# Reordering of the decay-weighted score products within the vector engine's per-chunk schedule of the attention stage

A Trainium2 kernel in raw Bass, reviewed for correctness before it was run.

## The reference

~~~python
import numpy as np
import jax
import jax.numpy as jnp
def _softmax(x, axis=-1):
    return jax.nn.softmax(x, axis=axis)
def _gelu(x):
    return jax.nn.gelu(x, approximate=True)
def _silu(x):
    return jax.nn.silu(x)
def _sigmoid(x):
    return jax.nn.sigmoid(x)
def _layernorm(x, axis=-1, eps=1e-05):
    m = jnp.mean(x, axis=axis, keepdims=True)
    v = jnp.var(x, axis=axis, keepdims=True)
    return (x - m) / jnp.sqrt(v + eps)
def _scatter_add(tgt, idx, src, axis=0):
    return tgt.at[idx].add(src)
def _segment_sum(src, seg, n):
    return jax.ops.segment_sum(src, seg, n)
kernel_name = 'mk_seq_preln_d1_jaxref_r8_90a8a0'
def setup_inputs(seed: int=0):
    np.random.seed(seed)
    _w = jnp.asarray
    def _L0_attn_setup():
        import jax, jax.numpy as jnp
        import numpy as np
        from jax import lax
        H, KVH, D, CHUNK = (32, 8, 128, 128)
        ROPE_THETA = 10000.0
        RMS_EPS = 1e-05
        def _rope_tables(L):
            inv_freq = 1.0 / ROPE_THETA ** (jnp.arange(0, D, 2, dtype=jnp.float32) / D)
            ang = jnp.arange(L, dtype=jnp.float32)[:, None] * inv_freq
            cos = jnp.concatenate([jnp.cos(ang), jnp.cos(ang)], axis=-1)[:, None, :]
            sin = jnp.concatenate([jnp.sin(ang), jnp.sin(ang)], axis=-1)[:, None, :]
            return (cos, sin)
        def _apply_rope(x, cos, sin):
            half = D // 2
            rot = jnp.concatenate([-x[..., half:], x[..., :half]], axis=-1)
            return x * cos + rot * sin
        key = jax.random.key(seed)
        ks = jax.random.split(key, 10)
        B, L, HID = (1, 512, 512)
        s = lambda fan: 1.0 / np.sqrt(fan)
        return {'hidden_states': jax.random.normal(ks[0], (B, L, HID), jnp.float32), 'Wq': jax.random.normal(ks[1], (H * D, HID), jnp.float32) * s(HID), 'Wk': jax.random.normal(ks[2], (KVH * D, HID), jnp.float32) * s(HID), 'Wv': jax.random.normal(ks[3], (KVH * D, HID), jnp.float32) * s(HID), 'Wo': jax.random.normal(ks[4], (HID, H * D), jnp.float32) * s(H * D), 'Wg': jax.random.normal(ks[5], (H * D, HID), jnp.float32) * (s(HID) * 2 ** (-2.5)), 'Win': jax.random.normal(ks[6], (H, HID), jnp.float32) * s(HID), 'dt_bias': jnp.zeros((H,), jnp.float32), 'A_log_bias': jnp.log(jax.random.uniform(ks[7], (H,), jnp.float32, 1.0, 16.0)), 'gnorm_w': jnp.ones((D,), jnp.float32)}
    _L0_attn_in = _L0_attn_setup()
    def _L0_ffn_setup():
        import jax, jax.numpy as jnp
        import numpy as np
        import math
        E, DK, R = (8, 32, 16)
        SCALING = 16.0 / 16.0
        key = jax.random.key(seed)
        ks = jax.random.split(key, 7)
        Bt, S, Din, Dout = (4, 256, 512, 512)
        x = jax.random.normal(ks[0], (Bt, S, Din), jnp.float32)
        W = jax.random.normal(ks[1], (Dout, Din), jnp.float32) * 0.02
        b = jnp.zeros((Dout,), jnp.float32)
        Wq = jax.random.normal(ks[2], (E * DK, Din), jnp.float32) * 0.02
        Wk = jax.random.normal(ks[3], (E * DK, Din), jnp.float32) * 0.02
        A = jax.random.normal(ks[4], (E, R, Din), jnp.float32) * 0.02
        Bm = jax.random.normal(ks[5], (E, Dout, R), jnp.float32) * 0.02
        return {'x': x, 'W': W, 'b': b, 'Wq': Wq, 'Wk': Wk, 'A': A, 'Bm': Bm}
    _L0_ffn_in = _L0_ffn_setup()
    _d = {'L0_attn_hidden_states': _L0_attn_in['hidden_states'], 'L0_attn_Wq': _L0_attn_in['Wq'], 'L0_attn_Wk': _L0_attn_in['Wk'], 'L0_attn_Wv': _L0_attn_in['Wv'], 'L0_attn_Wo': _L0_attn_in['Wo'], 'L0_attn_Wg': _L0_attn_in['Wg'], 'L0_attn_Win': _L0_attn_in['Win'], 'L0_attn_dt_bias': _L0_attn_in['dt_bias'], 'L0_attn_A_log_bias': _L0_attn_in['A_log_bias'], 'L0_attn_gnorm_w': _L0_attn_in['gnorm_w'], 'L0_ffn_W': _L0_ffn_in['W'], 'L0_ffn_b': _L0_ffn_in['b'], 'L0_ffn_Wq': _L0_ffn_in['Wq'], 'L0_ffn_Wk': _L0_ffn_in['Wk'], 'L0_ffn_A': _L0_ffn_in['A'], 'L0_ffn_Bm': _L0_ffn_in['Bm']}
    _x0 = _d['L0_attn_hidden_states']
    _d['L0_attn_hidden_states'] = jax.random.normal(jax.random.fold_in(jax.random.key(seed), 1), (4, 512, 512), dtype=_x0.dtype)
    del _x0
    return _d
def reference(L0_attn_hidden_states, L0_attn_Wq, L0_attn_Wk, L0_attn_Wv, L0_attn_Wo, L0_attn_Wg, L0_attn_Win, L0_attn_dt_bias, L0_attn_A_log_bias, L0_attn_gnorm_w, L0_ffn_W, L0_ffn_b, L0_ffn_Wq, L0_ffn_Wk, L0_ffn_A, L0_ffn_Bm):
    def _L0_attn_ref(hidden_states, Wq, Wk, Wv, Wo, Wg, Win, dt_bias, A_log_bias, gnorm_w):
        import jax, jax.numpy as jnp
        import numpy as np
        from jax import lax
        H, KVH, D, CHUNK = (32, 8, 128, 128)
        ROPE_THETA = 10000.0
        RMS_EPS = 1e-05
        def _rope_tables(L):
            inv_freq = 1.0 / ROPE_THETA ** (jnp.arange(0, D, 2, dtype=jnp.float32) / D)
            ang = jnp.arange(L, dtype=jnp.float32)[:, None] * inv_freq
            cos = jnp.concatenate([jnp.cos(ang), jnp.cos(ang)], axis=-1)[:, None, :]
            sin = jnp.concatenate([jnp.sin(ang), jnp.sin(ang)], axis=-1)[:, None, :]
            return (cos, sin)
        def _apply_rope(x, cos, sin):
            half = D // 2
            rot = jnp.concatenate([-x[..., half:], x[..., :half]], axis=-1)
            return x * cos + rot * sin
        B, L, HID = hidden_states.shape
        NC = L // CHUNK
        q = (hidden_states @ Wq.T).reshape(B, L, H, D)
        k = (hidden_states @ Wk.T).reshape(B, L, KVH, D)
        v = (hidden_states @ Wv.T).reshape(B, L, KVH, D)
        cos, sin = _rope_tables(L)
        q = _apply_rope(q, cos, sin)
        k = _apply_rope(k, cos, sin)
        k = jnp.repeat(k, H // KVH, axis=2)
        v = jnp.repeat(v, H // KVH, axis=2)
        dt = jax.nn.softplus(hidden_states @ Win.T + dt_bias)
        A = -jnp.exp(A_log_bias)
        g = dt * A
        def chunked(t):
            return t.transpose(0, 2, 1, 3).reshape(B, H, NC, CHUNK, D)
        qc, kc = (chunked(q), chunked(k))
        xc = chunked(v * dt[..., None])
        gc = g.transpose(0, 2, 1).reshape(B, H, NC, CHUNK)
        G = jnp.cumsum(gc, axis=-1)
        scores = jnp.einsum('bhnid,bhnjd->bhnij', qc, kc)
        idx = jnp.arange(CHUNK)
        causal = idx[:, None] >= idx[None, :]
        decay = jnp.where(causal, jnp.exp(G[..., :, None] - G[..., None, :]), 0.0)
        y_intra = jnp.einsum('bhnij,bhnjd->bhnid', scores * decay, xc)
        Glast = G[..., -1:]
        k_dec = kc * jnp.exp(Glast - G)[..., None]
        cstates = jnp.einsum('bhnjd,bhnje->bhnde', k_dec, xc)
        chunk_decay = jnp.exp(G[..., -1])
        def step(state, inp):
            dec, cs = inp
            return (state * dec + cs, state)
        init = jnp.zeros((B, H, D, D), hidden_states.dtype)
        _, prev = lax.scan(step, init, (chunk_decay.transpose(2, 0, 1)[..., None, None], cstates.transpose(2, 0, 1, 3, 4)))
        prev = prev.transpose(1, 2, 0, 3, 4)
        y_inter = jnp.einsum('bhnid,bhnde->bhnie', qc * jnp.exp(G)[..., None], prev)
        y = (y_intra + y_inter).reshape(B, H, L, D).transpose(0, 2, 1, 3)
        rms = jnp.sqrt(jnp.mean(jnp.square(y), axis=-1, keepdims=True) + RMS_EPS)
        y = y / rms * gnorm_w
        gate = (hidden_states @ Wg.T).reshape(B, L, H, D)
        y = y * (gate * jax.nn.sigmoid(gate))
        return y.reshape(B, L, H * D) @ Wo.T
    def _L0_ffn_ref(x, W, b, Wq, Wk, A, Bm):
        import jax, jax.numpy as jnp
        import numpy as np
        import math
        E, DK, R = (8, 32, 16)
        SCALING = 16.0 / 16.0
        Bt, S, Din = x.shape
        result = jnp.einsum('bsi,oi->bso', x, W) + b
        q = jnp.einsum('bsi,ni->bsn', x, Wq).reshape(Bt, S, E, DK)
        k = jnp.einsum('bsi,ni->bsn', x, Wk).reshape(Bt, S, E, DK)
        scores = jnp.einsum('bsed,bsed->bse', q, k) / math.sqrt(DK)
        w = jax.nn.softmax(scores, axis=-1)
        h = jnp.einsum('bsi,eri->bser', x, A)
        combined = jnp.einsum('bse,bser,eor->bso', w, h, Bm) * SCALING
        return result + combined
    x = L0_attn_hidden_states
    x = x + _L0_attn_ref(_layernorm(x, axis=-1), L0_attn_Wq, L0_attn_Wk, L0_attn_Wv, L0_attn_Wo, L0_attn_Wg, L0_attn_Win, L0_attn_dt_bias, L0_attn_A_log_bias, L0_attn_gnorm_w)
    x = x + _L0_ffn_ref(_layernorm(x, axis=-1), L0_ffn_W, L0_ffn_b, L0_ffn_Wq, L0_ffn_Wk, L0_ffn_A, L0_ffn_Bm)
    return x
_drawn_inputs = setup_inputs
def setup_inputs(seed=0):
    import zlib
    import numpy as np
    out = dict(_drawn_inputs(seed))
    spreads = {'L0_attn_dt_bias': (0.0, 0.8), 'L0_attn_gnorm_w': (1.0, 0.6), 'L0_ffn_b': (0.0, 0.1)}
    factors = {'L0_ffn_Wq': 8.0, 'L0_ffn_Wk': 8.0, 'L0_ffn_A': 4.894, 'L0_ffn_Bm': 4.896}
    for name, (base, spread) in spreads.items():
        noise = np.random.default_rng([zlib.crc32(name.encode()), seed]).standard_normal(out[name].shape)
        drawn = base * np.exp(spread * noise) if base else spread * noise
        out[name] = jnp.asarray(drawn.astype(out[name].dtype))
    for name, factor in factors.items():
        out[name] = (out[name] * factor).astype(out[name].dtype)
    return out
~~~

## The kernel before

This version passed the check below.

Parts that the change does not touch are left out, as marked.

~~~python
from contextlib import ExitStack
import numpy as np
import concourse.bass as bass
from concourse import mybir
ALU = mybir.AluOpType
ACT = mybir.ActivationFunctionType
AX = mybir.AxisListType
F32 = mybir.dt.float32
F32R = mybir.dt.float32r
P = 128
B, L, HID = 4, 512, 512
H, KVH, D = 32, 8, 128
C = 128
HG = H // KVH
NC = L // C
KT = HID // P
NT = B * NC
GW = HG * D
EPS = 1e-5
E, DK, R = 8, 32, 16
UNITS = 10
FIRST_UNITS = 6
ROPED = 1 + HG
TAB = 4
T_DT, T_NEGG, T_EXPG, T_W = range(TAB)
# ... lines 26 to 36 left out
def norm_stage(nc, io, keep):
# ... lines 38 to 40 left out
    with ExitStack() as ctx:
        def sb(name, shape, dt=F32):
            return ctx.enter_context(nc.sbuf_tensor(name, shape, dt))
        def pb(name, shape):
            return ctx.enter_context(nc.psum_tensor(name, shape, F32))
        def sem(name):
            return ctx.enter_context(nc.semaphore(name))
# ... lines 48 to 241 left out
def attention_stage(nc, io, keep):
    shared, tab, ident, g_dram, z_dram = (keep[k] for k in ("shared", "tab", "ident", "g_dram", "z_dram"))
    with ExitStack() as ctx:
        def sb(name, shape, dt=F32):
            return ctx.enter_context(nc.sbuf_tensor(name, shape, dt))
        def pb(name):
            return ctx.enter_context(nc.psum_tensor(name, [P, HG, P], F32))
        def sem(name):
            return ctx.enter_context(nc.semaphore(name))
# ... lines 251 to 301 left out
        GATE_UNIT, K_UNIT, V_UNIT, Q_UNIT = (0, 3, 5, 7), 1, 2, (4, 6, 8, 9)
# ... lines 303 to 400 left out
                      for kt in range(KT)]).then_inc(unit_done, 1)
            def next_unit(g, b, n, at):
                if not ahead(n):
                    return
                u = unit(n, at)
                wait_ge(pe, unit_free, u - 1)
                if b == B - 1 and at == K_UNIT:
                    pe.wait_ge(kv_split, g + 1)
                if b == B - 1 and at == Q_UNIT[0]:
                    pe.wait_ge(q_split, g + 1)
                w, w0 = (wkv, 0) if at == K_UNIT else (wkv, D) if at == V_UNIT else (wq, Q_UNIT.index(at) * D)
                project(w, w0, (b + 1) % B, bank(n, b, at))
            def v_turn(n):
                pe.wait_ge(v_set, n + 1)
                wait_ge(pe, tok_saved, 2 * n)
                for c in range(NC):
                    t = pe.transpose(p_tok[:, c, :], v_t[:, c * C:(c + 1) * C], ident[:, :])
                t.then_inc(tok_done, 1)
            def k_turn(n, b):
                pe.wait_ge(roped, ROPED * n + 1)
                pe.wait_ge(tok_saved, 2 * n + 1)
                for c in range(NC - 1):
                    t = pe.transpose(p_tok[:, c, :], k[:, b % 2, c * C:(c + 1) * C], ident[:, :])
                t.then_inc(tok_done, 1)
            def scores(n, b, c):
                if c == 0:
                    pe.wait_ge(roped, ROPED * (n + 1))
                wait_ge(pe, probs_set, NC * n + c)
                if c == 0:
                    pe.matmul(p_score[:, :, :], k[:, b % 2, c * C:(c + 1) * C], q[b % 2][:, :, c * C:(c + 1) * C],
                              start=True, stop=True).then_inc(score_done, 1)
                else:
                    pe.wait_ge(qk_lo_set, 3 * n + c)
                    wide(p_score[:, :, :], [([w[:, :] for w in k_part], [w[:, :, :] for w in q_part])]).then_inc(score_done, 1)
            def chunk_state(n, c):
                pe.wait_ge(xw_set, 3 * n + c + 1)
                if c == 0:
                    pe.wait_ge(tok_saved, 2 * n + 2)
                wait_ge(pe, state_set, 3 * n + c)
                pe.matmul(p_cst[:, :, :], k_tok[:, c, :], xw[:, c % 2, :, :], start=True, stop=True).then_inc(cst_done, 1)
            def inter(n, b, c):
                wait_ge(pe, state_set, 3 * n + c)
                wait_ge(pe, yint_set, 3 * n + c - 1)
                for h in range(HG):
                    mm = pe.matmul(p_inter[:, h, :], q[b % 2][:, h, c * C:(c + 1) * C], state[:, c % 2, h, :],
                                   start=True, stop=True)
                mm.then_inc(inter_done, 1)
            def intra(n, c):
                m = NC * n + c
                pe.wait_ge(probs_set, m + 1)
                pe.wait_ge(xc_set, m + 1)
                wait_ge(pe, y_set, m)
                for h in range(HG):
                    mm = pe.matmul(p_intra[:, h, :], probs[:, c % 2, h, :], xc[:, c % 2, h, :], start=True, stop=True)
                mm.then_inc(intra_done, 1)
            def z_turn(n, c):
                m = NC * n + c
                pe.wait_ge(z_set, m + 1)
                wait_ge(pe, zt_saved, m)
                for h in range(HG):
                    t = pe.transpose(p_zt[:, h, :], z[:, h, :], ident[:, :])
                t.then_inc(zt_done, 1)
            def first():
                project(wkv, 0, 0, p_proj[0])
                project(wkv, D, 0, p_proj[1])
                for h in range(HG):
                    pe.wait_ge(unit_free, h + 1)
                    project(wq, h * D, 0, p_proj[h % 2])
                v_turn(0)
                k_turn(0, 0)
            def step(g, b, n):
                gates(g, b, n, 0)
                if has_last(n):
                    z_turn(n - 1, 3)
                next_unit(g, b, n, K_UNIT)
                scores(n, b, 0)
                chunk_state(n, 0)
                next_unit(g, b, n, V_UNIT)
                intra(n, 0)
                for c in (1, 2):
                    scores(n, b, c)
                    gates(g, b, n, c)
                    chunk_state(n, c)
                    inter(n, b, c)
                    next_unit(g, b, n, Q_UNIT[c - 1])
                    intra(n, c)
                    z_turn(n, c - 1)
                scores(n, b, 3)
                if ahead(n):
                    v_turn(n + 1)
                gates(g, b, n, 3)
                if ahead(n):
                    k_turn(n + 1, b + 1)
                inter(n, b, 3)
                intra(n, 3)
                z_turn(n, 2)
                next_unit(g, b, n, Q_UNIT[2])
                next_unit(g, b, n, Q_UNIT[3])
            steps(pe, first, step)
            z_turn(B * KVH - 1, 3)
        @block.vector
        def _(dve):
            def split(w, pieces, hi_sem, done, g):
                for j, i in enumerate(pieces):
                    dve.wait_ge(hi_sem, len(pieces) * g + (j + 1 - len(pieces)))
                    lo = dve.tensor_tensor(dst(w[1], i), part(w_raw, i), dst(w[0], i).bitcast(F32), ALU.subtract)
                lo.then_inc(done, 1)
            def g_low(g, i):
                dve.wait_ge(g_hi, 2 * g - 2 + i)
                dve.tensor_tensor(dst(wg[1], i), part(w_raw, i), dst(wg[0], i).bitcast(F32), ALU.subtract).then_inc(g_split, 1)
            def rotate(bank_, r, n, b):
                s, half = (b + r) % 2, D // 2
                x = bank_[:, :, :].rearrange("p h t -> p (h t)")
                wait_ge(dve, roped, ROPED * n + r - 1)
                dve.tensor_tensor(rope_a[:, s, :], x, cos[:, :], ALU.mult)
                dve.tensor_tensor(rope_b[0:half, s, :], x[half:D, :], sin[0:half, :], ALU.mult)
                dve.tensor_tensor(rope_b[half:D, s, :], x[0:half, :], sin[half:D, :], ALU.mult).then_inc(rope_terms, 1)
            def rotate_next(g, b, n, at, r):
                if not ahead(n):
                    return
                u = unit(n, at)
                dve.wait_ge(unit_done, u + 1)
                rotate(bank(n, b, at), r, n + 1, b + 1)
                dve.wait_ge(rope_terms, ROPED * (n + 1) + r + 1)
                dve.sem_inc(unit_free, 1)
            def first():
                dve.memset(mhalf[:, :], -0.5).then_inc(const_set, 1)
                dve.memset(eps4[:, :], 4.0 * EPS).then_inc(const_set, 1)
                dve.wait_ge(tab_in, 32)
                for j in range(FIRST_UNITS):
                    dve.wait_ge(unit_done, j + 1)
                    if j == 1:
                        dve.tensor_copy(v_t[:, :], p_proj[1][:, :, :].rearrange("p h t -> p (h t)")).then_inc(v_set, 1)
                        dve.wait_ge(v_set, 1)
                    else:
                        r = 0 if j == 0 else j - 1
                        rotate(p_proj[j % 2], r, 0, 0)
                        dve.wait_ge(rope_terms, r + 1)
                    dve.sem_inc(unit_free, 1)
            def make_gate(g, b, n, c):
                m, u = NC * n + c, unit(n, GATE_UNIT[c])
                dve.wait_ge(tanh_set, m + 1)
                dve.scalar_tensor_tensor(gate[:, c % 2, :], tanh[:, :], 1.0,
                                         bank(n, b, GATE_UNIT[c])[:, :, :].rearrange("p h t -> p (h t)"),
                                         ALU.add, ALU.mult).then_inc(unit_free, 1)
            def make_probs(n, c):
                m = NC * n + c
                dve.wait_ge(score_done, m + 1)
                dve.wait_ge(decay_set, m + 1)
                dve.tensor_tensor(probs[:, c % 2], p_score[:, :, :], probs[:, c % 2], ALU.mult).then_inc(probs_set, 1)
            def qk_low(n, b, c):
                dve.wait_ge(qk_hi_set, 3 * n + c)
                at = slice(c * C, (c + 1) * C)
                dve.tensor_tensor(q_part[1][:, :, :], q[b % 2][:, :, at], q_part[0][:, :, :].bitcast(F32), ALU.subtract)
                dve.tensor_tensor(k_part[1][:, :], k[:, b % 2, at], k_part[0][:, :].bitcast(F32), ALU.subtract).then_inc(qk_lo_set, 1)
            def make_state(n, c):
                dve.wait_ge(cst_done, 3 * n + c + 1)
                if c == 0:
                    s = dve.tensor_copy(state[:, 1, :, :], p_cst[:, :, :])
                else:
                    for h in range(HG):
                        s = dve.scalar_tensor_tensor(state[:, (c + 1) % 2, h, :], state[:, c % 2, h, :],
                                                     chunk_decay[:, c, h:h + 1], p_cst[:, h, :], ALU.mult, ALU.add)
                s.then_inc(state_set, 1)
            def make_y(n, c):
                m = NC * n + c
                dve.wait_ge(intra_done, m + 1)
                if c == 0:
                    dve.tensor_copy(y[:, :, :], p_intra[:, :, :]).then_inc(y_set, 1)
                else:
                    wait_ge(dve, yint_set, 3 * n + c)
                    dve.tensor_tensor(y[:, :, :], p_intra[:, :, :], y_int[:, :, :], ALU.add).then_inc(y_set, 1)
            def make_z(n, c):
                m = NC * n + c
                dve.wait_ge(srstd_set, m + 1)
                wait_ge(dve, zt_done, m)
                for h in range(HG):
                    zz = dve.scalar_tensor_tensor(z[:, h, :], y[:, h, :], srstd[:, c, h:h + 1],
                                                  gate[:, c % 2, h * D:(h + 1) * D], ALU.mult, ALU.mult)
                zz.then_inc(z_set, 1)
            def opening_lows(n, pieces):
                if not ahead(n):
                    for k in pieces:
                        opening_low(dve, keep, k)
            def step(g, b, n):
                if group_ahead(g) and b == B - 1:
                    split(wq, (1, 2), q_hi, q_split, g + 1)
                make_gate(g, b, n, 0)
                rotate_next(g, b, n, K_UNIT, 0)
                make_probs(n, 0)
                make_state(n, 0)
                qk_low(n, b, 1)
                if ahead(n):
                    dve.wait_ge(unit_done, unit(n, V_UNIT) + 1)
                    dve.tensor_copy(v_t[:, :], bank(n, b, V_UNIT)[:, :, :].rearrange("p h t -> p (h t)")).then_inc(v_set, 1)
                    dve.wait_ge(v_set, n + 2)
                    dve.sem_inc(unit_free, 1)
                opening_lows(n, (0,))
                make_y(n, 0)
                opening_lows(n, (1,))
                make_z(n, 0)
                for c in (1, 2):
                    make_probs(n, c)
                    qk_low(n, b, c + 1)
                    make_gate(g, b, n, c)
                    make_state(n, c)
                    opening_lows(n, (2 * c,))
                    make_y(n, c)
                    opening_lows(n, (2 * c + 1,))
                    rotate_next(g, b, n, Q_UNIT[c - 1], c)
                    if c == 1 and group_ahead(g) and b == B - 2:
                        split(wkv, (0,), kv_hi, kv_split, g + 1)
                    make_z(n, c)
                make_probs(n, 3)
                make_gate(g, b, n, 3)
                opening_lows(n, (6,))
                make_y(n, 3)
                opening_lows(n, (7,))
                if group_ahead(g) and b == B - 1:
                    g_low(g + 1, 1)
                rotate_next(g, b, n, Q_UNIT[2], 3)
                make_z(n, 3)
                if group_ahead(g) and b == B - 1:
                    g_low(g + 1, 2)
                rotate_next(g, b, n, Q_UNIT[3], 4)
            steps(dve, first, step)
        @block.scalar
        def _(act):
            def split(w, pieces, done, g, loads):
                for i in pieces:
                    act.wait_ge(w_in[i], 16 * loads)
                    act.activation(dst(w[0], i), part(w_raw, i), ACT.Copy).then_inc(done, 1)
            def make_decay(n, b, c):
                act.wait_ge(masked_set, NC * n + c + 1)
                if c == 0:
                    act.wait_ge(stab_set, n + 1)
                wait_ge(act, intra_done, NC * n + c - 1)
                act.activation(chunk_decay[:, c, :], g_row[:, c % 2, :, C - 1], ACT.Exp)
                for h in range(HG):
                    e = act.activation(probs[:, c % 2, h, :], g_row[:, c % 2, h, :], ACT.Exp,
                                       bias=stab[:, b % 2, c, T_NEGG, h:h + 1])
                e.then_inc(decay_set, 1)
            def make_tanh(g, b, n, c):
                wait_ge(act, squares_set, NC * n + c)
                act.wait_ge(unit_done, unit(n, GATE_UNIT[c]) + 1)
                act.activation(tanh[:, :], bank(n, b, GATE_UNIT[c])[:, :, :].rearrange("p h t -> p (h t)"),
                               ACT.Tanh, scale=0.5).then_inc(tanh_set, 1)
            def qk_high(n, b, c):
                act.wait_ge(roped, ROPED * (n + 1))
                act.wait_ge(score_done, NC * n + c)
                at = slice(c * C, (c + 1) * C)
                act.activation(q_part[0][:, :, :], q[b % 2][:, :, at], ACT.Copy)
                act.activation(k_part[0][:, :], k[:, b % 2, at], ACT.Copy).then_inc(qk_hi_set, 1)
            def scale_inter(n, b, c):
                act.wait_ge(inter_done, 3 * n + c)
                wait_ge(act, y_set, NC * n + c)
                for h in range(HG):
                    s = act.activation(y_int[:, h, :], p_inter[:, h, :], ACT.Copy, scale=stab[:, b % 2, c, T_EXPG, h:h + 1])
                s.then_inc(yint_set, 1)
            def squares(n, c):
                act.wait_ge(y_set, NC * n + c + 1)
                for h in range(HG):
                    s = act.activation(tanh[:, h * D:(h + 1) * D], y[:, h, :], ACT.Square, scale=2.0 / float(np.sqrt(D)),
                                       accum_out=ssum[:, c, h:h + 1])
                s.then_inc(squares_set, 1)
            def save_z(n, c):
                m = NC * n + c
                act.wait_ge(zt_done, m + 1)
                wait_ge(act, z_out[c % 2], 16 * (2 * n + c // 2))
                act.activation(z_t[:, c % 2, :, :], p_zt[:, :, :], ACT.Copy).then_inc(zt_saved, 1)
            def save_v(n):
                act.wait_ge(tok_done, 2 * n + 1)
                wait_ge(act, xc_set, NC * n)
                wait_ge(act, xw_set, 3 * n)
                act.activation(v_tok[:, :, :], p_tok[:, :, :], ACT.Copy).then_inc(tok_saved, 1)
            def save_k(n):
                act.wait_ge(tok_done, 2 * n + 2)
                act.activation(k_tok[:, 0:NC - 1, :], p_tok[:, 0:NC - 1, :], ACT.Copy).then_inc(tok_saved, 1)
            def first():
                make_decay(0, 0, 0)
                save_v(0)
                save_k(0)
            def opening_highs(n, pieces):
                if not ahead(n):
                    for k in pieces:
                        opening_high(act, keep, k)
            def step(g, b, n):
                if group_ahead(g) and b == B - 1:
                    act.wait_ge(unit_done, UNITS * n + FIRST_UNITS)
                    split(wq, (1, 2), q_hi, g + 1, 2 * g + 1)
                make_tanh(g, b, n, 0)
                if has_last(n):
                    save_z(n - 1, 3)
                make_decay(n, b, 1)
                qk_high(n, b, 1)
                if not ahead(n):
                    act.wait_ge(keep["gn_in"], 16)
                opening_highs(n, (0, 1))
                squares(n, 0)
                for c in (1, 2):
                    qk_high(n, b, c + 1)
                    make_decay(n, b, c + 1)
                    make_tanh(g, b, n, c)
                    scale_inter(n, b, c)
                    if c == 1 and group_ahead(g) and b == B - 2:
                        act.wait_ge(unit_done, unit(n, V_UNIT) + 1)
                        split(wkv, (0,), kv_hi, g + 1, g + 1)
                    opening_highs(n, (2 * c, 2 * c + 1))
                    squares(n, c)
                    save_z(n, c - 1)
                if ahead(n):
                    save_v(n + 1)
                make_tanh(g, b, n, 3)
                if ahead(n):
                    save_k(n + 1)
                scale_inter(n, b, 3)
                if group_ahead(g) and b == B - 1:
                    split(wg, (1,), g_hi, g + 1, 2 * g + 2)
                opening_highs(n, (6, 7))
                squares(n, 3)
                if group_ahead(g) and b == B - 1:
                    split(wg, (2,), g_hi, g + 1, 2 * g + 2)
                save_z(n, 2)
                if ahead(n):
                    make_decay(n + 1, b + 1, 0)
            steps(act, first, step)
            save_z(B * KVH - 1, 3)
        @block.gpsimd
        def _(pool):
            def step_tables(g, b, n):
                pool.tensor_copy(stab[:, b % 2], tab[:, :, :, bass.ds(g * HG + b * H, HG)]).then_inc(stab_set, 1)
            def mask(n, c):
                pool.wait_ge(g_in[c % 2], 16 * (2 * n + c // 2 + 1))
                pool.tensor_tensor(g_row[:, c % 2], g_row[:, c % 2], before[:, :].unsqueeze(1).to_broadcast([P, HG, C]),
                                   ALU.add).then_inc(masked_set, 1)
            def add_rope(n, b, r):
                s = (b + r) % 2
                pool.wait_ge(rope_terms, ROPED * n + r + 1)
                out = k[:, b % 2, :] if r == 0 else q[b % 2][:, r - 1, :]
                pool.tensor_tensor(out, rope_a[:, s, :], rope_b[:, s, :], ALU.add).then_inc(roped, 1)
            def scaled_v(out, b, c, which):
                v = v_tok[:, c, :].unsqueeze(1).to_broadcast([P, HG, D])
                w = stab[:, b % 2, c, which, :].unsqueeze(2).to_broadcast([P, HG, D])
                return pool.tensor_tensor(out[:, c % 2], v, w, ALU.mult)
            def make_xc(n, b, c):
                if c == 0:
                    pool.wait_ge(tok_saved, 2 * n + 1)
                    pool.wait_ge(stab_set, n + 1)
                wait_ge(pool, intra_done, NC * n + c - 1)
                scaled_v(xc, b, c, T_DT).then_inc(xc_set, 1)
            def make_xw(n, b, c):
                wait_ge(pool, cst_done, 3 * n + (c - 1 if c else 0))
                scaled_v(xw, b, c, T_W).then_inc(xw_set, 1)
            def rms(n, c):
                m = NC * n + c
                pool.wait_ge(squares_set, m + 1)
                pool.tensor_tensor(svar[:, c, :], ssum[:, c, :], eps4[:, :], ALU.add).then_inc(svar_set, 1)
                pool.wait_ge(svar_set, m + 1)
                pool.tensor_tensor(srstd[:, c, :], svar[:, c, :], mhalf[:, :], ALU.pow).then_inc(srstd_set, 1)
            def first():
                pool.memset(before[:, :], 0.0).then_inc(mask_set, 1)
                pool.wait_ge(mask_set, 1)
                pool.affine_select(out=before[:, :], in_=before[:, :], compare_op=ALU.is_ge, fill=-1e30,
                                   base=0, pattern=[[1, C]], channel_multiplier=-1).then_inc(mask_set, 1)
                pool.wait_ge(const_set, 2)
                step_tables(0, 0, 0)
                pool.wait_ge(mask_set, 2)
                mask(0, 0)
                for r in range(ROPED):
                    add_rope(0, 0, r)
                make_xc(0, 0, 0)
                make_xw(0, 0, 0)
            def step(g, b, n):
                mask(n, 1)
                make_xc(n, b, 1)
                make_xw(n, b, 1)
                if ahead(n):
                    wait_ge(pool, yint_set, 3 * n)
                    step_tables(g if b < B - 1 else g + 1, (b + 1) % B, n + 1)
                    add_rope(n + 1, b + 1, 0)
                rms(n, 0)
                mask(n, 2)
                make_xc(n, b, 2)
                make_xw(n, b, 2)
                rms(n, 1)
                if ahead(n):
                    add_rope(n + 1, b + 1, 1)
                mask(n, 3)
                make_xc(n, b, 3)
                rms(n, 2)
                if ahead(n):
                    add_rope(n + 1, b + 1, 2)
                    mask(n + 1, 0)
                    make_xc(n + 1, b + 1, 0)
                    make_xw(n + 1, b + 1, 0)
                rms(n, 3)
                if ahead(n):
                    add_rope(n + 1, b + 1, 3)
                    add_rope(n + 1, b + 1, 4)
            steps(pool, first, step)
HP = 8
NP = H // HP
WH = 2
NW = H // WH
WPZ = HP // WH
SLOTS = 4
Z, WO, WS = "z", "wo", "ws"
OPENING = [(Z, 0, 0), (WO, 0), (Z, 1, 0), (WO, 1), (WO, 2), (WO, 3), (WO, 4), (WO, 5),
           (WO, 6), (WO, 7), (Z, 0, 1), (WO, 8), (Z, 1, 1), (WO, 9),
           (WO, 10), (WO, 11), (Z, 0, 2), (WO, 12), (Z, 1, 2), (WO, 13),
           (WO, 14), (WO, 15), (Z, 0, 3), (Z, 1, 3)] + [(WS, kt) for kt in range(KT)]
SPLIT_EARLY = 8
LOADED_EARLY = SPLIT_EARLY + SLOTS
assert len(OPENING) % SLOTS == 0 and WH * (SPLIT_EARLY - 2) <= (B - 1) * KT
# ... lines 815 to 862 left out
def output_stage(nc, io, keep):
# ... lines 864 to 866 left out
    SCALE = 1.0 / float(np.sqrt(np.float32(DK)))
    with ExitStack() as ctx:
        def sb(name, shape, dt=F32):
            return ctx.enter_context(nc.sbuf_tensor(name, shape, dt))
        def pb(name, shape=(P, HID)):
            return ctx.enter_context(nc.psum_tensor(name, list(shape), F32))
        def sem(name):
            return ctx.enter_context(nc.semaphore(name))
# ... lines 875 to 1120 left out
def build(nc, io):
    with ExitStack() as ctx:
        def sb(stack, name, shape, dt=F32):
            return stack.enter_context(nc.sbuf_tensor(name, shape, dt))
        keep = {"g_dram": nc.dram_tensor("g_scratch", [NC, B, KVH, HG, C], F32).ap(),
                "z_dram": nc.dram_tensor("z_scratch", [NT, P, H, C], F32).ap(),
# ... lines 1127 to 1133 left out
        keep["z_out"] = [ctx.enter_context(nc.semaphore(f"z_out{i}")) for i in range(2)]
        keep["raw_in"] = [ctx.enter_context(nc.semaphore(f"raw_in{i}")) for i in range(SLOTS)]
        for name in ("gn_in", "hi_set", "lo_set", "heads_done"):
            keep[name] = ctx.enter_context(nc.semaphore(name))
# ... lines 1138 to 1155 left out
def kernel(**inputs):
# ... lines 1157 to 1183 left out
    io = {k: nc.dram_tensor(f"in_{k}", v.shape, _mybir.dt.from_np(v.dtype), kind="ExternalInput").ap()
          for k, v in arrays.items()}
    io["out"] = nc.dram_tensor("out_dram", (B * L, HID), _mybir.dt.float32, kind="ExternalOutput").ap()
# ... lines 1187 to 1190 left out
~~~

## The change

The vector engine forms the decay-weighted scores of chunk c+1 before it normalises and gates the output of chunk c. The normalisation waits for the squares on ScalarE and the power on GpSimd, so the multiplication for the next chunk fills that wait. It also releases TensorE's next `intra` product and the `p_score` bank sooner. The operations, buffers and semaphore counts stay the same; only the order of instructions on one queue changes.

~~~diff
--- before.py
+++ after.py
@@ -597,11 +597,11 @@
                     dve.sem_inc(unit_free, 1)
                 opening_lows(n, (0,))
                 make_y(n, 0)
                 opening_lows(n, (1,))
+                make_probs(n, 1)
                 make_z(n, 0)
                 for c in (1, 2):
-                    make_probs(n, c)
                     qk_low(n, b, c + 1)
                     make_gate(g, b, n, c)
                     make_state(n, c)
                     opening_lows(n, (2 * c,))
@@ -609,10 +609,10 @@
                     opening_lows(n, (2 * c + 1,))
                     rotate_next(g, b, n, Q_UNIT[c - 1], c)
                     if c == 1 and group_ahead(g) and b == B - 2:
                         split(wkv, (0,), kv_hi, kv_split, g + 1)
+                    make_probs(n, c + 1)
                     make_z(n, c)
-                make_probs(n, 3)
                 make_gate(g, b, n, 3)
                 opening_lows(n, (6,))
                 make_y(n, 3)
                 opening_lows(n, (7,))
~~~

## The check

The check is the build for the chip, then a run in the instruction-level simulator with its race detector on. The run must end, and the outputs must be finite and agree with the reference within bounds. The ways it can end:

A. it passes
B. a data race: two accesses to the same memory (SBUF, PSUM or DRAM) that nothing orders, a PSUM bank conflict among them
C. a semaphore race: a wait that different increments can meet, or an increment or clear that is not ordered with a wait and can change what the wait sees
D. deadlock or hang: instructions wait on each other for ever, whether the build finds the cycle, the simulator stops, or the run times out
E. NaN or inf turns up in an output or on the way
F. wrong values: finite, but they differ from the reference by more than the check allows
G. a read of memory that was never written or still holds another tile's data, or an access out of bounds
H. the build refuses the kernel: no space, an operand or instruction that the hardware rules do not allow, or a check of the builder such as low-precision accumulation
I. the chip stops the program with an error

## The review, before the run

In each step, `make_probs(n, 1)`, `(n, 2)` and `(n, 3)` move ahead of `make_z(n, 0)`, `(n, 1)` and `(n, 2)`. Let m = 4n + c.

**Deadlock is the first risk.** VectorE now blocks on `score_done` and `decay_set` for chunk c+1 before it publishes `z_set` for chunk c. Neither producer may need that `z_set`.

- `scores(n, 1)` follows `intra(n, 0)` on TensorE. It needs `probs_set` ≥ 4n+1 and `qk_lo_set` ≥ 3n+1, and VectorE issues both earlier. `z_turn(n, 0)` comes later on TensorE.
- `scores(n, 2)` follows `z_turn(n, 0)`, which needs `z_set` ≥ 4n+1. `make_z(n, 0)` still precedes `make_probs(n, 2)`. `qk_low(n, b, 2)` opens the c = 1 trip. `intra(n, 1)` needs `probs_set` ≥ 4n+2 and `y_set` ≥ 4n+1, both already given.
- `scores(n, 3)` follows `z_turn(n, 1)`, which needs `z_set` ≥ 4n+2 from `make_z(n, 1)` in the previous trip, and `zt_saved` ≥ 4n+1 from `save_z(n, 0)`. `qk_low(n, b, 3)` opens the c = 2 trip. `next_unit` for `Q_UNIT[1]` needs unit 4 freed, and the rotation in trip c = 1 frees it.
- `make_decay(n, c+1)` precedes `squares(n, c)` on ScalarE. `make_z(n, c)` waits through `srstd_set` for those squares. The decay therefore cannot depend on `make_z(n, c)`, or the earlier version would already have hung. This also covers the DMA loads of `g_row` that the excerpt omits.
- `mask(n, 3)` on GpSimd follows `rms(n, 1)` and `add_rope(n+1, b+1, 1)`. Their inputs come from `make_y(n, 1)` and the rotation, both before `make_probs(n, 3)`.

The last step adds `opening_lows`. They keep their positions relative to every `make_probs`. The matching `opening_highs` follow the `make_decay` that the next `make_probs` needs. No cycle appears there.

**`probs` and `p_score`.** `make_decay` fills `probs[:, c % 2]` after `intra_done` ≥ m−1, so `intra(n, c-2)` has finished reading. `make_probs` waits for `decay_set` ≥ m+1 and `score_done` ≥ m+1. `scores` overwrites `p_score` only after `probs_set` ≥ m. None of this relied on the waits inside `make_z`. Each `[P, HG, P]` fp32 PSUM tensor is 2 KiB per partition, a whole bank. An earlier read of `p_score` therefore shares no bank with `p_intra` or `p_zt`.

**Orderings that `probs_set` used to carry.** It no longer implies that `make_z` of the previous chunk finished, so each downstream user was checked.

- `z` and `p_zt`: `z_turn` waits for `z_set` and `zt_saved` itself, and `make_z` waits for `zt_done` ≥ m.
- `p_intra`: `intra` waits for `y_set` ≥ m.
- `chunk_decay`: `make_decay(n+1, 1)` waits for `intra_done` ≥ 4n+4, hence for `make_probs(n, 3)`. That still follows `make_state(n, 1)` and `make_state(n, 2)`.
- `xc` waits for `intra_done`, and `state` is ordered by `cst_done`. Neither involves `make_z`.

**`y`, `gate`, `tanh`.** `make_z(n, c)` still precedes `make_y(n, c+1)`, so its `srstd_set` wait still protects `y` from being overwritten during `squares`. `make_gate(n, c+2)` still follows `make_z(n, c)` on the same queue. `squares` reuses `tanh` after `y_set`, which follows `make_gate`.

**`q_part`, `k_part`.** `qk_low(n, b, c+1)` still follows `make_probs(n, c)`. Independently, `qk_high` waits for `score_done` ≥ 4n+c before the parts are replaced.

**Counts.** Each step still calls `make_probs` for c = 0, 1, 2, 3 once and in order. `probs_set` rises by four per step from VectorE alone. The trip c = 2 calls `make_probs(n, 3)`, and there is no c = 4 call. The order of `unit_free` increments is unchanged.

**Numerics, shapes and space.** Every instruction has the same operands, so values, dtypes and allocation do not change.

The place that deserves the least trust is `make_probs(n, 3)` ahead of `make_z(n, 2)`. It has the longest chain: TensorE through `z_turn(n, 1)`, ScalarE through `save_z(n, 0)`, and GpSimd through `mask(n, 3)`. Each link ends in VectorE work issued earlier.

Chances: A 95%, B 1.5%, C 0.5%, D 2%, E 0.2%, F 0.4%, G 0.2%, H 0.1%, I 0.1%.

Forecast: A

## The result

The version failed with a data race.

~~~text
RaceCondition: Single-core race (core 0)
WRITE(y) without proper synchronization with prior op READ(y) which is DVE instruction #107, but this WRITE is only synchronized with DVE instructions through #106.
Prior Instruction I-4182 : DVE TensorScalarPtr wait:S[srstd_set]>=1 out=[dt.float32@z_set:[[512, 128], [1, 128]]] in=[dt.float32@y_set:[[512, 128], [1, 128]], dt.float32@srstd_set:[[16, 128], [1, 1]], dt.float32@gate_set:[[1024, 128], [1, 128]]] op0=AluOpType.mult reverse0=False op1=AluOpType.mult reverse1=False apply_transpose=False is_tensor_scalar_addr=False is_scalar_tensor_tensor=True is_tensor_tensor_scan=False negate_second_output=False 
Current Instruction I-4198 : DVE TensorTensor wait:S[yint_set]>=1 out=[dt.float32@y_set:[[512, 128], [1, 512]]] in=[dt.float32@p_intra_set:[[512, 128], [1, 512]], dt.float32@y_int_set:[[512, 128], [1, 512]]] op=AluOpType.add  update:S[y_set]++1
~~~

## The repair

A later version passed the same check. Against the failing version:

~~~diff
--- before.py
+++ after.py
@@ -558,18 +558,19 @@
                 if c == 0:
                     s = dve.tensor_copy(state[:, 1, :, :], p_cst[:, :, :])
                 else:
                     for h in range(HG):
                         s = dve.scalar_tensor_tensor(state[:, (c + 1) % 2, h, :], state[:, c % 2, h, :],
                                                      chunk_decay[:, c, h:h + 1], p_cst[:, h, :], ALU.mult, ALU.add)
                 s.then_inc(state_set, 1)
             def make_y(n, c):
                 m = NC * n + c
+                wait_ge(dve, z_set, m)
                 dve.wait_ge(intra_done, m + 1)
                 if c == 0:
                     dve.tensor_copy(y[:, :, :], p_intra[:, :, :]).then_inc(y_set, 1)
                 else:
                     wait_ge(dve, yint_set, 3 * n + c)
                     dve.tensor_tensor(y[:, :, :], p_intra[:, :, :], y_int[:, :, :], ALU.add).then_inc(y_set, 1)
             def make_z(n, c):
                 m = NC * n + c
                 dve.wait_ge(srstd_set, m + 1)
~~~

## Why

**The fault.** `make_z(n, c)` reads `y` in four per-head instructions: `dve.scalar_tensor_tensor(z[:, h, :], y[:, h, :], ...)`. `make_y(n, c+1)` then overwrites the single `y` buffer: `dve.tensor_tensor(y[:, :, :], p_intra[:, :, :], y_int[:, :, :], ALU.add)`. Both run on VectorE and keep their program order. The race detector does not accept that order alone; it wants a semaphore chain from the read's completion to the write.

**How the earlier version supplied it.** No wait in `make_y` names `make_z`. The chain was indirect. `make_probs(n, 1)` stood after `make_z(n, 0)`, so its `probs_set` increment covered the reads before it. TensorE's `intra(n, 1)` waits with `pe.wait_ge(probs_set, m + 1)` and raises `intra_done`. `make_y(n, 1)` waits with `dve.wait_ge(intra_done, m + 1)`. Through `probs_set` and `intra_done`, VectorE learned that its own `make_z(n, 0)` had finished.

**What the change did.** `make_probs(n, 1)` now precedes `make_z(n, 0)`. The same chain therefore vouches only for work up to `make_probs(n, 1)`.

**Matching the message.** The prior instruction waits `srstd_set>=1`. In `make_z` that value is m + 1, so m = 0: it is the first head of `make_z(0, 0)`, VectorE #107. The current instruction waits `yint_set>=1`, which is 3n + c, so n = 0 and c = 1: it is `make_y(0, 1)`. If `opening_lows` emits nothing at n = 0, the VectorE operation just before #107 is `make_probs(0, 1)`. That agrees with "only synchronized with DVE instructions through #106". The write covers 512 columns, so it overlaps the 128 columns read.

**The other wait.** The `yint_set` wait does not help. `scale_inter(0, 1)` depends on `inter_done` and on `y_set` ≥ 1, and `inter(0, 1)` on `state_set` ≥ 1. `make_y(0, 0)` and `make_state(0, 0)` raise those counts, and both precede `make_z(0, 0)`. `z_turn(n, 0)`, which does wait on `z_set`, stands after `intra(n, 1)` on TensorE and so contributes nothing to the `intra_done` count that `make_y(n, 1)` waits for.

By the same reading, `make_y(n, 2)` and `make_y(n, 3)` lost their order in the same way. TensorE's `z_turn` lags by one chunk there too. `make_y(n, 0)` kept it, because `make_probs(n, 0)` still follows `make_z(n-1, 3)`. The printed message shows only the first pair.

**The repair.** The single added line is `wait_ge(dve, z_set, m)` in `make_y`. `make_z` raises `z_set` once per chunk, on its last head. `z_set` ≥ m therefore means that the `make_z` of chunk m − 1 has completed all four heads. For `make_y(0, 1)` it waits for 1, which only `make_z(0, 0)` supplies.

This is a cure: the write is held until its reader is done. It cannot deadlock on its own queue, since that `make_z` is issued earlier. At c = 0 the wait repeats an order that already held. The repair diff leaves the reordering itself in place, and that version passed.

**Not settled.** The bodies of `unit`, `gates`, `ahead` and the `wait_ge` helper are left out, so the claim about c = 2 and c = 3 rests on the printed lines. No run isolates those pairs.

## On a chip

Harm on a chip looks unlikely, and no run on hardware is shown: VectorE executes in order, and by the code ten VectorE operations separate the flagged read from the write when `opening_lows` adds none. The nearest pair is closer: with no `opening_lows`, one operation, `make_gate(n, 3)`, stands between the last head of `make_z(n, 2)` and `make_y(n, 3)`. The Trainium skill, "VectorE: DVE Perf Modes", reports stale same-engine reads after a write only for consecutive operations and says one intervening operation removes them; it measures no write overtaking an earlier read, so this is inference.

## The review in hindsight

The review found the right carrier and then left the one affected buffer off its list. Under "Orderings that `probs_set` used to carry" it says: "It no longer implies that `make_z` of the previous chunk finished, so each downstream user was checked." The list covers `z`, `p_zt`, `p_intra`, `chunk_decay`, `xc` and `state`, but not `y`.

`y` was handled elsewhere: "`make_z(n, c)` still precedes `make_y(n, c+1)`, so its `srstd_set` wait still protects `y` from being overwritten during `squares`." That closes the ScalarE reader. For the VectorE reader, `make_z` itself, it names nothing beyond queue order.

The code showed the missing chain before any run. `make_y` has only two waits, on `intra_done` and `yint_set`. Following each back to the latest VectorE instruction it vouches for gives `make_probs(n, 1)` and `make_y(n, 0)`, both now before `make_z(n, 0)`. GpSimd elsewhere waits on its own semaphore between dependent instructions, as in `pool.wait_ge(svar_set, m + 1)` before the instruction that reads `svar`, a sign that program order alone is not relied on.

The deadlock analysis, placed first, was sound, but the reordering's real exposure was this reuse.

## What to carry to other kernels

When an instruction that raises a semaphore moves earlier on its queue, list every instruction it has jumped ahead of, and every buffer those instructions read or write. That increment no longer vouches for any of them, and the same engine's own later overwrites may have relied on it too. For each reuse of a single buffer, trace every wait before the write back to the last instruction it proves complete, and compare that with the last reader. A direct wait on the reader's own semaphore, as in the repair, does not depend on where the other instructions of such a chain stand, while a chain through another engine does. Check still that the reader is issued before the wait and that the count is right.
